# A change to a kernel

A Trainium2 kernel in raw Bass. Each change is traced through the code before it is run; then its result is given, and at the end why.

## The inputs

From the reference program:

~~~python
kernel_name = 'mk_rec_standalone_d1_rec_r8_f6aee1'
~~~

The reference program's inputs, by name, type and shape:

~~~text
r_items: int32 [1024, 50]
r_inputs: int32 [1024, 50]
r_alias_inputs: int32 [1024, 50]
L0_rec_item_features: float32 [12501, 128]
L0_rec_adj_row: int32 [150000]
L0_rec_adj_col: int32 [150000]
L0_rec_adj_val: float32 [150000]
L0_rec_emb: float32 [12501, 128]
L0_rec_w_1: float32 [256, 128]
L0_rec_w_2: float32 [128, 1]
L0_rec_glu1_w: float32 [128, 128]
L0_rec_glu1_b: float32 [128]
L0_rec_glu2_w: float32 [128, 128]
~~~

## The kernel

This version passes the check below. Parts that the changes do not touch are left out, as marked.

~~~python
from contextlib import ExitStack
import numpy as np
import concourse.bass as bass
from concourse import mybir
F32 = mybir.dt.float32
BF16 = mybir.dt.bfloat16
F16 = mybir.dt.float16
I32 = mybir.dt.int32
ALU = mybir.AluOpType
ACT = mybir.ActivationFunctionType
AX = mybir.AxisListType
P = 128
N, D = 12501, 128
E = 150000
EP = 125
EC = E // EP
R = 256
NB = -(-N // R)
NBLK = NB * R // P
FULL, LAST = N // P, N % P
GS = 8
SUB = 10
SC = GS * SUB
CHUNKS = [80, 160, 320, 320, 320]
assert sum(CHUNKS) == EC
W = 4
RING = 4
PW = 5
ROUND = W * RING
PTURN = PW * RING
CAPS = [-(-((EP * c + NB * (P - 1)) // P) // ROUND) * ROUND for c in CHUNKS]
CMAX, CAPMAX = max(CHUNKS), max(CAPS)
TILES = sum(CAPS)
TPAD = TILES + ROUND
TILE0 = [sum(CAPS[:k]) for k in range(len(CAPS) + 1)]
COL0 = [sum(CHUNKS[:k]) for k in range(len(CHUNKS) + 1)]
K = len(CHUNKS)
MID = CAPMAX // 2
LO = 11
COLBITS = 14
QT = -(-CAPMAX // P)
B, L = 1024, 50
ST = B // P
OBW = 512
OB = -(-N // OBW)
OG = 5
SG = 4
SGS = [(l, min(SG, L - l)) for l in range(0, L, SG)]
NG = len(SGS)
GL = 10
PIECES = 7
TR = NBLK // SG
W_K, EPS = 12.0, 1e-12
assert OB == 5 * OG and NBLK % PIECES == 0 and ST % 2 == 0
def build(nc, x, out):
    ctx = ExitStack()
    with ctx:
        def sb(name, shape, dt):
            return ctx.enter_context(nc.sbuf_tensor(name, shape, dt))
        def sem(name):
            return ctx.enter_context(nc.semaphore(name))
        WORDS = 48640
        arena = sb("arena", [P, WORDS], F32)
        top = [0]
        def view(words, shape, dt, at=None, parts=P):
            start = top[0] if at is None else at
            if at is None:
                top[0] += words
            assert start + words <= WORDS, (start, words)
            v = arena[0:parts, start:start + words]
            if dt is not F32:
                v = v.bitcast(dt)
            names = " ".join("abcd"[:len(shape)])
            sizes = {"abcd"[n]: s for n, s in enumerate(shape)}
            if len(shape) > 1:
                v = v.rearrange(f"p ({names}) -> p {names}", **sizes)
            return v
        ACCW = NBLK * D
        acc = view(ACCW, [ACCW], F32)[:, 0:NBLK * D]
        low = top[0]
        rows = view(EC, [EC], I32)
        cols = view(EC, [EC], I32)
        vals = view(EC, [EC], F32)
        CPAD = CMAX + PW
        lo, hi, v1, v2, v3, qf, tf, t0, t1, pk = (view(CPAD, [CPAD], F32 if n < 7 else I32) for n in range(10))
        r1 = view(CMAX, [CMAX], F32)
        binb = view(CMAX // 2, [CMAX], BF16)
        vb = view(CMAX // 2, [CMAX], BF16)
        oh = view(CMAX * NB // 2, [CMAX, NB], BF16)
        GMAX = CMAX // GS
        cnt_w = NB * GMAX
        cnt_at = top[0]
        top[0] += cnt_w
        inc_at = top[0]
        top[0] += cnt_w
        picked = view(2 * GS * NB, [2, GS, NB], F32)
        rst_at = top[0]
        oht = view(2 * PW * CAPMAX // 2, [2, PW, CAPMAX], BF16)
        ohq = view(2 * PW * P // 2, [2, PW, P], BF16)
        ohi = view(2 * PW * 2 * P // 2, [2, PW, 2 * P], F16)
        ohv = view(2 * PW * 3 * P // 2, [2, PW, 3 * P], BF16)
        high = top[0] = max(top[0], low + ACCW + 2 * L * P + (5 * ST + 1) * L)
        idx_s = view(TPAD, [TPAD], I32)
        row_s = view(TPAD, [TPAD], F32)
        val_s = view(TPAD, [TPAD], F32)
        gath = view(RING * W * D, [RING, W, D], F32)
        hot = view(2 * W * R, [2, W, R], F32)
        total = view(ACCW, [ACCW], F32, at=low)
        seq = [view(L * D, [L, D], F32, at=a) for a in (0, low + ACCW)]
        stage = view(2 * OG * OBW, [2, OG * OBW], F32, at=L * D)
        nh_at = low + ACCW + L * D
        nh = view(L * P, [L * P], F32, at=nh_at)
        items_i, alias_i, inputs_i = (view(ST * L, [ST, L], I32, at=nh_at + n * ST * L) for n in range(3))
        wrap = view(ST * L, [ST, L], F32, at=nh_at + 3 * ST * L)
        top[0] = nh_at + L * P
        items_f = view(ST * L, [ST, L], F32)
        alias_f = view(ST * L, [ST, L], F32)
        mask = view(ST * L, [ST, L], F32)
        idx_f = view((ST + 1) * L, [ST + 1, L], F32)
        scrap = view(ST * L, [ST, L], F32)
        assert top[0] <= high
        top[0] = high
        seq_t = view(2 * SG * P, [2, SG * P], F32)
        gate = view(2 * SG * P, [2, SG * P], F32)
# ... lines 125 to 139 left out
        tab = sb("tab", [1, TPAD], I32)
        iring = sb("iring", [P, RING * W], I32)
        idx50 = sb("idx50", [P, 2, L], I32)
        w1a, w1b, g1, g2, g1_t, g2_t = (sb(n, [P, P], F32) for n in ("w1a", "w1b", "g1", "g2", "g1_t", "g2_t"))
# ... lines 144 to 151 left out
        iota_q = sb("iota_q", [P, P], BF16)
        iota_t = sb("iota_t", [P, CAPMAX], BF16)
        iota_r = sb("iota_r", [P, R], F32)
        iota_tq = sb("iota_tq", [P, QT], F32)
# ... lines 156 to 160 left out
        def bank(name):
            return ctx.enter_context(nc.psum_tensor(name, [P, 512], F32))
        ps_idx, ps_val = bank("ps_idx"), bank("ps_val")
        ps_rank = [bank("ps_rank0"), bank("ps_rank1")]
        ps_app = [ctx.enter_context(nc.psum_tensor(f"ps_app{n}", [P, W, R], F32)) for n in range(2)]
        s_rows, s_cols, s_vals = sem("rows_in"), sem("cols_in"), sem("vals_in")
        s_const = sem("constants_made")
        s_cz = sem("constants_cleared")
        s_dve = sem("vector_step")
        s_oh = sem("bins_onehot")
        s_ct = sem("group_counts")
        s_ctc = sem("group_counts_copied")
        s_cum = sem("prefix_counts")
        s_binof = sem("bin_of_tile")
        s_row1 = sem("bin_row_turned")
        s_tab = sem("bin_table_stored")
        s_rank = sem("ranks_summed")
        s_pick = sem("ranks_picked")
        s_pd = sem("perm_onehots")
        s_pa = sem("perm_values")
        s_pm = sem("perm_matmuls")
        s_pz = sem("perm_banks_done")
        s_ev = sem("perm_banks_read")
        s_idx = sem("indices_in_ring")
        s_g = [sem(f"gathered{n}") for n in range(RING)]
        s_hot = sem("rows_onehot")
        s_mm = sem("tile_products")
        s_add = sem("halves_added")
        s_acc = sem("tiles_added")
        s_clear = sem("accumulator_clear")
        s_h1 = sem("layer1_done")
        s_h1w = sem("layer1_stored")
        s_emb = sem("embeddings_in")
        s_out = [sem(f"out_stored{n}") for n in range(2)]
        s_w, s_w2 = sem("weights_in"), sem("weights2_in")
        s_wt, s_wtc = sem("weights_turned"), sem("weights_copied")
        s_sorted = sem("edges_sorted")
# ... lines 198 to 229 left out
        h1 = nc.dram_tensor("h1_rows", [NBLK * P, D], F32, kind="Internal").ap()
        comb = nc.dram_tensor("combined_rows", [NBLK * P, D], F32, kind="Internal").ap()
# ... lines 232 to 235 left out
        ps_score = [ps_app[1][:, 2 * n:2 * n + 2, :].rearrange("p a b -> p (a b)") for n in range(2)]
        def wait(eng, s, value):
            if not isinstance(value, int) or value > 0:
                eng.wait_ge(s, value)
        def session_steps(eng, step):
            step(0, 0, None)
            with eng.Fori(0, (ST - 2) // 2) as i:
                step(2 * i + 1, 1, (i, 0))
                step(2 * i + 2, 0, (i, 1))
            step(ST - 1, 1, ((ST - 2) // 2, 0))
        LASTC = ((ST - 1) // 2, 1)
        def score_block(c, j):
            i, par = c
            n = OB * par + j
            return n % 2, OB * i + n // 2 + 1, j * OBW, min(OBW, N - j * OBW)
        def evacuate_scores(eng, mine, c, j):
# ... lines 252 to 255 left out
            q, m = j // OG, OG * par + j // OG
            eng.wait_ge(s_sc[b], n)
            eng.wait_ge(s_rsc, 2 * i + par + 1)
            eng.wait_ge(s_free, 2 * OG * i + m + 1)
            dst = stage[:, m % 2, (j % OG) * OBW:(j % OG) * OBW + w]
            scale = rsc[:, par:par + 1]
            if mine:
                ins = eng.activation(dst, ps_score[b][:, 0:w], ACT.Copy, scale=scale)
            else:
                ins = eng.tensor_scalar(dst, ps_score[b][:, 0:w], scale, None, ALU.mult)
            ins.then_inc(s_scev[b], 1)
        halves = [c // W for c in CAPS]
        units = [c // PW for c in CHUNKS]
        phases = halves + [TILES // W]
        idx_base = [sum(phases[:n]) + RING * n for n in range(K + 2)]
        hot_base = [sum(phases[:n]) + 2 * n for n in range(K + 2)]
        mm_base = [sum(phases[:n]) for n in range(K + 2)]
        unit_base = [sum(units[:n]) for n in range(K + 1)]
        made_base = [b + n for n, b in enumerate(unit_base)]
        subs = [c // SC for c in CHUNKS]
        sub_base = [sum(subs[:n]) for n in range(K + 1)]
        block = ctx.enter_context(nc.Block())
        def loop(eng, count, body, start=0):
            if count > start:
                with eng.Fori(start, count) as i:
                    body(i)
        def merged(eng, k, apply_turn, perm_turn):
            a = CAPS[k] // ROUND
            p = CHUNKS[k + 1] // PTURN if k + 1 < K else 0
            both = min(a, p)
            def two(i):
                for h in range(RING):
                    apply_turn(k, i, h)
                    perm_turn(k + 1, i, h)
            loop(eng, both, two)
            loop(eng, a, lambda i: [apply_turn(k, i, h) for h in range(RING)], both)
            loop(eng, p, lambda i: [perm_turn(k + 1, i, h) for h in range(RING)], both)
        @block.sync
        def _(sp):
            sp.dma_start(rows[0:EP, :], x["row"].rearrange("(p j) -> p j", p=EP)).then_inc(s_rows, 16)
            sp.dma_start(cols[0:EP, :], x["col"].rearrange("(p j) -> p j", p=EP)).then_inc(s_cols, 16)
            sp.dma_start(vals[0:EP, :], x["val"].rearrange("(p j) -> p j", p=EP)).then_inc(s_vals, 16)
            for t, src in ((w1a, x["w1"][0:P, :]), (w1b, x["w1"][P:2 * P, :]), (g1, x["g1"]), (g2, x["g2"]),
                           (pos, x["emb"][0:L, :]), (w2, x["w2"])):
                sp.dma_start(t[:], src).then_inc(s_w, 16)
            sp.dma_start(gb[:], x["gb"].rearrange("(p a) -> p a", a=1)).then_inc(s_w, 16)
            def load_table(dst, src, s):
                v = dst.rearrange("p (b d) -> p b d", d=D)
                sp.dma_start(v[:, 0:FULL, :], src[0:FULL * P, :].rearrange("(b p) d -> p b d", p=P)).then_inc(s, 16)
                sp.dma_start(v[0:LAST, FULL, :], src[FULL * P:N, :]).then_inc(s, 16)
            sp.wait_ge(s_sorted, 1)
            load_table(total, x["emb"], s_emb)
            for dst, src in ((items_i, "items"), (alias_i, "alias"), (inputs_i, "inputs")):
                sp.dma_start(dst, x[src].rearrange("(t p) l -> p t l", p=P)).then_inc(s_ids, 16)
            sp.wait_ge(s_h1, 1)
            sp.dma_start(h1.rearrange("(b p) d -> p b d", p=P),
                         acc.rearrange("p (b d) -> p b d", d=D)).then_inc(s_h1w, 16)
            sp.wait_ge(s_h1w, 16)
            sp.wait_ge(s_total, 1)
            load_table(acc, x["feat"], s_feat)
            comb_v = comb.rearrange("(b p) d -> p b d", p=P)
            for q in range(PIECES):
                w = NBLK // PIECES
                sp.wait_ge(s_comb, q + 1)
                sp.dma_start(comb_v[:, q * w:q * w + w, :],
                             acc[:, q * w * D:(q + 1) * w * D].rearrange("p (b d) -> p b d", d=D)).then_inc(s_combw, 16)
            sp.sem_inc(s_free, 2)
            def store_scores(c):
                i, par = c
                for q in range(OB // OG):
                    m = OG * par + q
                    j = q * OG + OG - 1
                    n = OB * par + j
                    sp.wait_ge(s_scev[0], OB * i + n // 2 + 1)
                    sp.sem_inc(s_staged, 1)
                    sp.wait_ge(s_scev[1], OB * i + (n + 1) // 2)
                    sp.sem_inc(s_staged, 1)
                    w = min(OG * OBW, N - q * OG * OBW)
                    sp.dma_start(out[bass.ds((2 * i + par) * P, P), q * OG * OBW:q * OG * OBW + w],
                                 stage[:, m % 2, 0:w]).then_inc(s_out[m % 2], 16)
                    sp.wait_ge(s_out[m % 2], 16 * (OG * i + m // 2 + 1))
                    sp.sem_inc(s_free, 1)
            with sp.Fori(0, ST // 2) as i:
                store_scores((i, 0))
                store_scores((i, 1))
        @block.gpsimd
        def _(pool):
            kw = dict(allow_small_or_imprecise_dtypes=True)
            pool.iota(iota_bin[:], [[1, NB]], base=0, channel_multiplier=0, **kw).then_inc(s_const, 1)
            pool.iota(iota_q[:], [[1, P]], base=0, channel_multiplier=0, **kw).then_inc(s_const, 1)
            pool.iota(iota_t[:], [[1, CAPMAX]], base=-MID, channel_multiplier=0, **kw).then_inc(s_const, 1)
            pool.iota(iota_r[:], [[1, R]], base=0, channel_multiplier=0, **kw).then_inc(s_const, 1)
            pool.iota(iota_tq[:], [[P, QT]], base=0, channel_multiplier=1, **kw).then_inc(s_const, 1)
            pool.memset(ones_b[:], 1.0).then_inc(s_cz, 1)
            pool.memset(ones_f[:], 1.0).then_inc(s_cz, 1)
            pool.memset(zero_b[:], 0.0).then_inc(s_cz, 1)
            pool.memset(ident[:], 0.0).then_inc(s_cz, 1)
            pool.wait_ge(s_cz, 4)
            pool.affine_select(out=ident[:], in_=ident[:], compare_op=ALU.not_equal, fill=1.0,
                               base=0, pattern=[[-1, P]], channel_multiplier=1).then_inc(s_const, 1)
            pool.affine_select(out=below[:], in_=ones_b[:], compare_op=ALU.is_ge, fill=0.0,
                               base=-1, pattern=[[1, P]], channel_multiplier=-1).then_inc(s_const, 1)
            for k in range(K + 1):
                table = x["emb"] if k < K else h1
                if k == K:
                    pool.wait_ge(s_h1w, 16)
                def turn(i):
                    for h in range(RING):
                        pool.wait_ge(s_idx, idx_base[k] + i * RING + h + 1)
                        pool.sem_inc(s_cz, 1)
                        for u in range(W):
                            n = h * W + u
                            pool.indirect_dma_start(
                                out=gath[:, h, u, :], out_offset=None, in_=table[:, :],
                                in_offset=bass.IndirectOffsetOnAxis(ap=iring[:, n:n + 1], axis=0),
                            ).then_inc(s_g[h], 16)
                loop(pool, phases[k] // RING, turn)
            pool.wait_ge(s_combw, 16 * PIECES)
            with pool.Fori(0, ST // 2) as i:
                for par in range(2):
                    pool.wait_ge(s_sidx, 2 * i + par + 1)
                    pool.sem_inc(s_cz, 1)
                    for l in range(L):
                        pool.indirect_dma_start(
                            out=seq[par][:, l, :], out_offset=None, in_=comb[:, :],
                            in_offset=bass.IndirectOffsetOnAxis(ap=idx50[:, par, l:l + 1], axis=0),
                        ).then_inc(s_seq[par][l // GL], 16)
        CONSTS = 7
        @block.vector
        def _(dve):
            steps = [0]
            def link(ins):
                steps[0] = steps[0] + 1
                ins.then_inc(s_dve, 1)
                dve.wait_ge(s_dve, steps[0])
            def prep(k):
# ... lines 392 to 400 left out
                link(dve.scalar_tensor_tensor(out=pk[e, 0:c], in0=t1[e, 0:c], scalar=float(1 << COLBITS),
                                              in1=cols[e, at], op0=ALU.mult, op1=ALU.add))
                link(dve.tensor_scalar(t0[e, 0:c], pk[e, 0:c], (1 << LO) - 1, None, ALU.bitwise_and))
                link(dve.tensor_scalar(t1[e, 0:c], pk[e, 0:c], LO, None, ALU.arith_shift_right))
# ... lines 405 to 409 left out
                dve.tensor_copy(v1[e, 0:c], vb[e, 0:c])
                link(dve.tensor_tensor(r1[e, 0:c], vals[e, at], vb[e, 0:c], ALU.subtract))
                link(dve.tensor_copy(vb[e, 0:c], r1[e, 0:c]))
                dve.tensor_copy(v2[e, 0:c], vb[e, 0:c])
                link(dve.tensor_tensor(v3[e, 0:c], r1[e, 0:c], vb[e, 0:c], ALU.subtract))
            def rank(k):
                c, e = CHUNKS[k], slice(0, EP)
                G = c // GS
                cnt = view(cnt_w, [cnt_w], F32, at=cnt_at)[:, 0:NB * G]
                inc = view(cnt_w, [cnt_w], F32, at=inc_at)[:, 0:NB * G]
                rst = view(cnt_w, [cnt_w], F32, at=rst_at)[:, 0:NB * G]
                cnt3, inc3, rst3 = (v.rearrange("p (b g) -> p b g", g=G) for v in (cnt, inc, rst))
                def onehot(i):
                    at = bass.ds(i * SC, SC)
                    dve.tensor_tensor(oh[e, at, :], binb[e, at].unsqueeze(2).to_broadcast([EP, SC, NB]),
                                      iota_bin[e, :].unsqueeze(1).to_broadcast([EP, SC, NB]),
                                      ALU.is_equal).then_inc(s_oh, 1)
                loop(dve, subs[k], onehot)
                link(dve.memset(rst, 1.0))
                link(dve.memset(rst3[:, :, 0:1], 0.0))
                dve.wait_ge(s_ctc, 1 + sub_base[k + 1])
                link(dve.tensor_tensor_scan(inc, rst, cnt, 0.0, ALU.mult, ALU.add))
                link(dve.tensor_scalar(tiles_i[:].unsqueeze(2), inc3[:, :, G - 1:G], float(P - 1), None, ALU.add))
                link(dve.tensor_scalar(tiles_i[:], tiles_i[:], 7, None, ALU.arith_shift_right))
                link(dve.tensor_copy(tiles_f[:], tiles_i[:]))
                link(dve.tensor_tensor_scan(tiles_inc[:], ones_f[:, 0:NB], tiles_f[:], 0.0, ALU.mult, ALU.add))
                link(dve.tensor_tensor(base[:], tiles_inc[:], tiles_f[:], ALU.subtract))
                link(dve.tensor_scalar(base[:], base[:], float(P), None, ALU.mult))
                link(dve.tensor_tensor(inc, inc, cnt, ALU.subtract))
                dve.tensor_tensor(cnt3, inc3, base[:].unsqueeze(2).to_broadcast([P, NB, G]),
                                  ALU.add).then_inc(s_cum, 1)
                link(dve.tensor_tensor(past[:], iota_tq[:].unsqueeze(2).to_broadcast([P, QT, NB - 1]),
                                       tiles_inc[:, 0:NB - 1].unsqueeze(1).to_broadcast([P, QT, NB - 1]),
                                       ALU.is_ge))
                link(dve.tensor_reduce(bin_of[:], past[:], AX.X, ALU.add))
                dve.tensor_scalar(bin_of[:], bin_of[:], float(R), None, ALU.mult).then_inc(s_binof, 1)
                dve.wait_ge(s_row1, k + 1)
                dve.tensor_copy(tab[0:1, TILE0[k]:TILE0[k + 1]], ps_rank[1][0:1, 0:CAPS[k]]).then_inc(s_tab, 1)
                def sub_batch(i):
                    for g in range(SUB):
                        n = g % 2
                        dve.wait_ge(s_rank, sub_base[k] * SUB + i * SUB + g + 1)
                        ins = dve.tensor_tensor(
                            picked[e, n], ps_rank[n][e, 0:GS * NB].rearrange("p (s b) -> p s b", b=NB),
                            oh[e, bass.ds(i * SC + g * GS, GS), :], ALU.mult)
                        ins.then_inc(s_pick, 1)
                        dve.wait_ge(s_pick, 2 + sub_base[k] * SUB + i * SUB + g + 1)
                        dve.tensor_reduce(r1[e, bass.ds(i * SC + g * GS, GS)], picked[e, n], AX.X, ALU.add)
                loop(dve, subs[k], sub_batch)
                link(dve.memset(picked[0:1, 0, 0, 0:1], 0.0))
                link(dve.tensor_copy(pk[e, 0:c], r1[e, 0:c]))
                link(dve.tensor_scalar(t0[e, 0:c], pk[e, 0:c], 7, None, ALU.arith_shift_right))
                link(dve.tensor_scalar(t1[e, 0:c], pk[e, 0:c], P - 1, None, ALU.bitwise_and))
                dve.tensor_scalar(tf[e, 0:c], t0[e, 0:c], float(-MID), None, ALU.add)
                link(dve.tensor_copy(qf[e, 0:c], t1[e, 0:c]))
            def make_unit(at0, n, cap):
                e = slice(0, EP)
                for u in range(PW):
                    at = bass.ds(at0 + u, 1)
                    dve.tensor_scalar(ohq[e, n, u, :], iota_q[e, :], qf[e, at], None, ALU.is_equal)
                    dve.tensor_scalar(ohi[e, n, u, 0:P], iota_q[e, :], qf[e, at], lo[e, at],
                                      ALU.is_equal, ALU.mult)
                    ins = dve.tensor_scalar(oht[e, n, u, 0:cap], iota_t[e, 0:cap], tf[e, at], None,
                                            ALU.is_equal)
                ins.then_inc(s_pd, 1)
            def start_perm(k):
                wait(dve, s_pd, made_base[k])
                make_unit(0, 0, CAPS[k])
            def perm_turn(k, i, h):
                dve.wait_ge(s_pm, unit_base[k] + i * RING + h + 1)
                make_unit(i * PTURN + (h + 1) * PW, 1 - h % 2, CAPS[k])
            def evacuate(k):
                cap, at = CAPS[k], slice(TILE0[k], TILE0[k + 1])
                dve.wait_ge(s_pz, k + 1)
                word = arena[:, cnt_at:cnt_at + cap].bitcast(I32)
                part = arena[:, inc_at:inc_at + cap].bitcast(I32)
                link(dve.tensor_scalar(word, ps_idx[:, 0:cap], 64.0, None, ALU.mult))
                link(dve.tensor_scalar(idx_s[:, at], word, (1 << COLBITS) - 1, None, ALU.bitwise_and))
                link(dve.tensor_scalar(part, word, COLBITS, None, ALU.arith_shift_right))
                link(dve.tensor_copy(row_s[:, at], part))
                link(dve.tensor_copy(val_s[:, at], ps_val[:, 0:cap]))
                link(dve.memset(picked[0:1, 0, 0, 0:1], 0.0))
                dve.sem_inc(s_ev, 1)
            def fill(t, h):
                dve.tensor_copy(iring[:, h * W:h * W + W], idx_s[:, bass.ds(t, W)]).then_inc(s_idx, 1)
            def make_hot(t, n, u):
                at = bass.ds(t, 1)
                return dve.tensor_scalar(hot[:, n, u, :], iota_r[:], row_s[:, at], val_s[:, at],
                                         ALU.is_equal, ALU.mult)
            def start_apply(k):
                first = TILE0[k] if k < K else 0
                if k:
                    dve.wait_ge(s_idx, idx_base[k])
                    dve.wait_ge(s_hot, hot_base[k])
                for h in range(RING):
                    fill(first + h * W, h)
                for n in range(2):
                    for u in range(W):
                        ins = make_hot(first + n * W + u, n, u)
                    ins.then_inc(s_hot, 1)
            regs = [[dve.alloc_register(f"bin_{h}_{u}") for u in range(W)] for h in range(RING)]
            def apply_turn(k, i, h):
                n = h % 2
                first = TILE0[k] if k < K else 0
                t = i * ROUND + (first + h * W)
                done = mm_base[k] * W
                dve.load(regs[h], tab[0:1, bass.ds(t, W)])
                offs = [dve.snap(r, min_val=0, max_val=(NB - 1) * R) for r in regs[h]]
                dve.wait_ge(s_mm, mm_base[k] + i * RING + h + 1)
                fill(t + ROUND, h)
                for u in range(W):
                    part = target(k)[:, bass.ds(offs[u], R)]
                    dve.wait_ge(s_acc, 1 + done + i * ROUND + h * W + u)
                    ins = dve.tensor_tensor(part, part, ps_app[n][:, u, :], ALU.add)
                    ins.then_inc(s_acc, 1)
                    last = make_hot(t + 2 * W + u, n, u)
                last.then_inc(s_hot, 1)
                dve.wait_ge(s_acc, 1 + done + i * ROUND + h * W + W)
                dve.sem_inc(s_add, 1)
            def target(k):
                return acc if k < K else total
            for v in (lo, qf, tf):
                link(dve.memset(v[0:EP, :], 0.0))
            link(dve.memset(acc, 0.0))
            link(dve.memset(idx_s, 0))
            link(dve.memset(row_s, 0.0))
            link(dve.memset(val_s, 0.0))
            link(dve.memset(tab[:], 0))
            dve.sem_inc(s_acc, 1)
            dve.sem_inc(s_add, 2)
            dve.sem_inc(s_pick, 2)
            dve.wait_ge(s_const, CONSTS)
            prep(0)
            rank(0)
            start_perm(0)
            loop(dve, CHUNKS[0] // PTURN, lambda i: [perm_turn(0, i, h) for h in range(RING)])
            evacuate(0)
            for k in range(K):
# ... lines 548 to 559 left out
            dve.wait_ge(s_emb, 32)
            dve.tensor_tensor(total, total, acc, ALU.add).then_inc(s_total, 1)
            dve.wait_ge(s_ids, 48)
            link(dve.tensor_copy(items_f, items_i))
# ... lines 564 to 574 left out
            def select(i):
                dve.wait_ge(s_sel, ST * i + 1)
                for t in range(ST):
                    dve.scalar_tensor_tensor(out=scrap[:, t, :], in0=iota_r[:, 0:L], scalar=alias_f[:, t, bass.ds(i, 1)],
                                             in1=items_f[:, t, :], op0=ALU.is_equal, op1=ALU.mult,
                                             accum_out=idx_f[:, t, bass.ds(i, 1)]).then_inc(s_sel, 1)
            loop(dve, L, lambda i: [select(i), [apply_turn(K, i, h) for h in range(RING)]])
            loop(dve, phases[K] // RING, lambda i: [apply_turn(K, i, h) for h in range(RING)], L)
# ... lines 583 to 585 left out
            for q in range(PIECES):
                at = slice(q * w, q * w + w)
                dve.scalar_tensor_tensor(out=acc[:, at], in0=total[:, at], scalar=1.0 / 3, in1=acc[:, at],
                                         op0=ALU.mult, op1=ALU.add).then_inc(s_comb, 1)
            def fill_session(t, par):
                dve.tensor_copy(idx50[:, par, :], idx_f[:, t, :] if isinstance(t, int) else
                                idx_f[:, bass.ds(t, 1), :].rearrange("p a l -> p (a l)")).then_inc(s_sidx, 1)
            fill_session(0, 0)
            dve.wait_ge(s_combw, 16 * PIECES)
# ... lines 595 to 600 left out
            def scale_rows(first, count, n, r):
                wait(dve, s_turned, r - 1)
                dve.tensor_tensor(turn_in[:, n, 0:count, :], total3[:, bass.ds(first, count), :],
                                  row_n[:, bass.ds(first, count)].unsqueeze(2).to_broadcast([P, count, D]),
                                  ALU.mult).then_inc(s_scaled, 1)
            scale_rows(0, SG, 0, 0)
            scale_rows(SG, SG, 1, 1)
            def scale_two(i):
                for n in range(2):
                    scale_rows(i * 2 * SG + n * SG, SG, n, 2 * i + n)
            loop(dve, TR // 2, scale_two, 1)
            scale_rows(TR * SG, NBLK - TR * SG, 0, TR)
            def session(t, par, c):
                for g, (l0, wl) in enumerate(SGS):
                    n = (par * NG + g) % 2
                    dve.wait_ge(s_tr, t * NG + g + 1)
                    wait(dve, s_m1, t * NG + g - 1)
                    dve.tensor_copy(seq_t[:, n, 0:wl * P], ps_turn[n][:, 0:wl * P]).then_inc(s_seqt, 1)
                    for l in range(l0, l0 + wl):
                        m = mask[:, bass.ds(t, 1), l]
                        if l == 0:
                            ins = dve.tensor_scalar(hs, seq[par][:, l, :], m, None, ALU.mult)
                        else:
                            ins = dve.scalar_tensor_tensor(out=hs, in0=seq[par][:, l, :], scalar=m, in1=hs,
                                                           op0=ALU.mult, op1=ALU.add)
                        link(ins)
                    if c:
                        for j in (2 * g, 2 * g + 1):
                            if j < OB:
                                evacuate_scores(dve, 0, c, j)
                wait(dve, s_ht, t)
                dve.tensor_scalar(hs_n, hs, cinv[:, bass.ds(t, 1)], None, ALU.mult).then_inc(s_hsn, 1)
                dve.wait_ge(s_bt, t * NG + NG)
                link(dve.tensor_tensor(beta, ps_beta, mask[:, bass.ds(t, 1), :].rearrange("p a l -> p (a l)"), ALU.mult))
                for l in range(L):
                    b = beta[:, l:l + 1]
                    if l == 0:
                        ins = dve.tensor_scalar(sess, seq[par][:, l, :], b, None, ALU.mult)
                    else:
                        ins = dve.scalar_tensor_tensor(out=sess, in0=seq[par][:, l, :], scalar=b, in1=sess,
                                                       op0=ALU.mult, op1=ALU.add)
                    link(ins)
                dve.sem_inc(s_sess, 1)
                fill_session(t + 2, par) if not (isinstance(t, int) and t + 2 > ST) else None
                dve.scalar_tensor_tensor(out=sess_sq, in0=sess, scalar=1.0, in1=sess, op0=ALU.mult, op1=ALU.mult,
                                         accum_out=ss[:, par:par + 1]).then_inc(s_ss, 1)
                dve.wait_ge(s_root, t + 1)
                link(dve.tensor_scalar(rsc[:, par:par + 1], root[:, par:par + 1], EPS, None, ALU.max))
                link(dve.reciprocal(rsc[:, par:par + 1], rsc[:, par:par + 1]))
                link(dve.tensor_scalar(rsc[:, par:par + 1], rsc[:, par:par + 1], W_K, None, ALU.mult))
                dve.sem_inc(s_rsc, 1)
            per = 2 * L + 1 + 3
            first = steps[0]
            def step(t, par, c):
                steps[0] = first + t * per
                session(t, par, c)
            session_steps(dve, step)
            steps[0] = first + ST * per
            for j in range(OB):
                evacuate_scores(dve, 0, LASTC, j)
        @block.tensor
        def _(pe):
            pe.wait_ge(s_const, CONSTS)
            pe.sem_inc(s_pm, 1)
            pe.wait_ge(s_w, 16 * 7)
            pe.transpose(ps_app[0][:, 0, 0:P], g1[:], ident[:])
            pe.transpose(ps_app[0][:, 0, P:2 * P], g2[:], ident[:])
            pe.transpose(ps_app[0][:, 1, 0:L], pos[:], ident[0:L, 0:L]).then_inc(s_wt, 1)
            pe.wait_ge(s_wtc, 3)
            pe.matmul(ps_app[0][:, 1, L:2 * L], w1a[:], pos_t[:], start=True, stop=True).then_inc(s_wt, 1)
            pe.wait_ge(s_wtc, 4)
            def rank(k):
                c = CHUNKS[k]
                G = c // GS
                cnt3 = view(cnt_w, [cnt_w], F32, at=cnt_at)[:, 0:NB * G].rearrange("p (b g) -> p b g", g=G)
                pe.wait_ge(s_pick, 2 + sub_base[k] * SUB)
                def counts(i):
                    pe.wait_ge(s_oh, sub_base[k] + i + 1)
                    pe.wait_ge(s_ctc, 1 + sub_base[k] + i)
                    o = oh[0:EP, bass.ds(i * SC, SC), :].rearrange("p (g s) b -> p g s b", s=GS)
                    for s in range(GS):
                        ins = pe.matmul(ps_rank[0][:, 0:SUB * NB], ones_b[0:EP, :], o[:, :, s, :],
                                        start=(s == 0), stop=(s == GS - 1))
                    ins.then_inc(s_ct, 1)
                loop(pe, subs[k], counts)
                pe.wait_ge(s_binof, k + 1)
                for q in range(-(-CAPS[k] // P)):
                    w = min(P, CAPS[k] - q * P)
                    ins = pe.matmul(ps_rank[1][0:1, q * P:q * P + w], bin_of[:, q:q + 1], ident[:, 0:w],
                                    start=True, stop=True)
# ... lines 691 to 693 left out
                def sub_batch(i):
                    for g in range(SUB):
                        n = g % 2
                        pe.wait_ge(s_pick, sub_base[k] * SUB + i * SUB + g + 1)
                        dst = ps_rank[n][0:EP, 0:GS * NB]
                        pe.matmul(dst, below[0:EP, 0:EP], oh[0:EP, bass.ds(i * SC + g * GS, GS), :],
                                  start=True, stop=False)
                        for s in range(GS - 1):
                            col = oh[0:EP, bass.ds(i * SC + g * GS + s, 1), :]
                            pe.matmul(ps_rank[n][0:EP, (s + 1) * NB:GS * NB], ones_b[0:EP, 0:EP],
                                      col.to_broadcast([EP, GS - 1 - s, NB]), start=False, stop=False)
                        cum = cnt3[0:1, :, bass.ds(i * SUB + g, 1)].rearrange("p b g -> p g b")
                        pe.matmul(dst, ones_f[0:1, 0:EP], cum.to_broadcast([1, GS, NB]),
                                  start=False, stop=True).then_inc(s_rank, 1)
                loop(pe, subs[k], sub_batch)
            def open_banks(k):
                if k:
                    pe.wait_ge(s_ev, k)
                for b in (ps_idx, ps_val):
                    pe.matmul(b[:, 0:CAPS[k]], zero_b[:, :], iota_t[:, 0:CAPS[k]], start=True, stop=False,
                              skip_group_check=True)
            def perm_turn(k, i, h):
                n, cap = h % 2, CAPS[k]
                pe.wait_ge(s_pa, unit_base[k] + i * RING + h + 1)
                for u in range(PW):
                    o = oht[0:EP, n, u, 0:cap]
                    for m in range(2):
                        pe.matmul(ps_idx[:, 0:cap], ohi[0:EP, n, u, m * P:m * P + P], o,
                                  start=False, stop=False, skip_group_check=True)
                    for m in range(3):
                        ins = pe.matmul(ps_val[:, 0:cap], ohv[0:EP, n, u, m * P:m * P + P], o,
                                        start=False, stop=False, skip_group_check=True)
                ins.then_inc(s_pm, 1)
            def close_banks(k):
                for b in (ps_idx, ps_val):
                    ins = pe.matmul(b[:, 0:CAPS[k]], zero_b[:, :], iota_t[:, 0:CAPS[k]], start=False, stop=True,
                                    skip_group_check=True)
                ins.then_inc(s_pz, 1)
            def apply_turn(k, i, h):
                n = h % 2
                used = mm_base[k] // RING * 64
                pe.wait_ge(s_hot, hot_base[k] + i * RING + h + 1)
                pe.wait_ge(s_g[h], used + i * 64 + 64)
                pe.wait_ge(s_add, mm_base[k] + i * RING + h + 1)
                for u in range(W):
                    for r in range(R // P):
                        ins = pe.matmul(ps_app[n][:, u, r * P:r * P + P], hot[:, n, u, r * P:r * P + P],
                                        gath[:, h, u, :], start=True, stop=True)
                ins.then_inc(s_mm, 1)
            rank(0)
            open_banks(0)
            loop(pe, CHUNKS[0] // PTURN, lambda i: [perm_turn(0, i, h) for h in range(RING)])
            close_banks(0)
            for k in range(K):
# ... lines 748 to 751 left out
                if k + 1 < K:
                    close_banks(k + 1)
            loop(pe, phases[K] // RING, lambda i: [apply_turn(K, i, h) for h in range(RING)])
            def turn_rows(count, n, r):
                pe.wait_ge(s_scaled, r + 1)
                wait(pe, s_norm, r - 1)
                for b in range(count):
                    ins = pe.transpose(ps_turn[n][:, b * P:b * P + P], turn_in[:, n, b, :], ident[:])
                ins.then_inc(s_turned, 1)
# ... lines 761 to 765 left out
            def scores(c, j):
                i, par = c
                b, n, at, w = score_block(c, j)
                if j == 0:
                    pe.wait_ge(s_sstc, 2 * i + par + 1)
                wait(pe, s_scev[b], n - 1)
                pe.matmul(ps_score[b][:, 0:w], sess_t[:, par, :], total[:, at:at + w],
                          start=True, stop=True).then_inc(s_sc[b], 1)
            def session(t, par, c):
                half = t // 2 if isinstance(t, int) else c[0] + (1 - par)
                def hidden(g):
                    l0, wl = SGS[g]
                    pe.wait_ge(s_seqt, t * NG + g + 1)
                    wait(pe, s_psm, t * 2 * NG + g - 1)
                    pe.matmul(ps_hid[g % 2][:, 0:wl * P], w1b[:], seq_t[:, (par * NG + g) % 2, 0:wl * P],
                              start=True, stop=True).then_inc(s_m1, 1)
                for g, (l0, wl) in enumerate(SGS):
                    n = (par * NG + g) % 2
                    wait(pe, s_seqt, t * NG + g - 1)
                    for l in range(l0, l0 + wl):
                        if l % GL == 0:
# ... lines 787 to 799 left out
                def gates(g):
                    l0, wl = SGS[g]
                    pe.wait_ge(s_psm, t * 2 * NG + NG + g + 1)
                    n = (par * NG + g) % 2
                    for l in range(l0, l0 + wl):
                        ins = pe.matmul(ps_beta[:, l:l + 1], gate[:, n, (l - l0) * P:(l - l0 + 1) * P], w2[:],
                                        start=True, stop=True)
                    ins.then_inc(s_bt, 1)
                for g, (l0, wl) in enumerate(SGS):
                    use = NG + g
                    pe.wait_ge(s_psm, t * 2 * NG + max(g + 1, use - 1))
# ... lines 811 to 817 left out
                pe.wait_ge(s_sess, t + 1)
                pe.transpose(ps_sess, sess, ident[:]).then_inc(s_sst, 1)
            session_steps(pe, session)
            for j in range(OB):
                scores(LASTC, j)
        @block.scalar
        def _(act):
            act.sem_inc(s_ctc, 1)
            def counts(k):
                G = CHUNKS[k] // GS
                cnt3 = view(cnt_w, [cnt_w], F32, at=cnt_at)[:, 0:NB * G].rearrange("p (b g) -> p b g", g=G)
                def copy(i):
                    act.wait_ge(s_ct, sub_base[k] + i + 1)
                    act.activation(cnt3[:, :, bass.ds(i * SUB, SUB)],
                                   ps_rank[0][:, 0:SUB * NB].rearrange("p (g b) -> p b g", b=NB),
                                   ACT.Copy).then_inc(s_ctc, 1)
                loop(act, subs[k], copy)
            def perm_turn(k, i, h):
                n, e = h % 2, slice(0, EP)
                act.wait_ge(s_pd, made_base[k] + i * RING + h + 1)
                for u in range(PW):
                    at = bass.ds(i * PTURN + h * PW + u, 1)
                    act.activation(ohi[e, n, u, P:2 * P], ohq[e, n, u, :], ACT.Copy, scale=hi[e, at])
                    for m, v in enumerate((v1, v2, v3)):
                        ins = act.activation(ohv[e, n, u, m * P:m * P + P], ohq[e, n, u, :], ACT.Copy,
                                             scale=v[e, at])
                ins.then_inc(s_pa, 1)
            act.wait_ge(s_wt, 1)
            act.activation(g1_t[:], ps_app[0][:, 0, 0:P], ACT.Copy).then_inc(s_wtc, 1)
            act.activation(g2_t[:], ps_app[0][:, 0, P:2 * P], ACT.Copy).then_inc(s_wtc, 1)
            act.activation(pos_t[:], ps_app[0][:, 1, 0:L], ACT.Copy).then_inc(s_wtc, 1)
            act.wait_ge(s_wt, 2)
            act.activation(pos_w[:], ps_app[0][:, 1, L:2 * L], ACT.Copy).then_inc(s_wtc, 1)
            for k in range(K):
                counts(k)
                loop(act, CHUNKS[k] // PTURN, lambda i: [perm_turn(k, i, h) for h in range(RING)])
            act.wait_ge(s_comb, PIECES)
            total3 = total.rearrange("p (b d) -> p b d", d=D)
            act.sem_inc(s_rss, 1)
            def squares(i):
                act.wait_ge(s_rss, i + 1)
                act.activation(square, total3[:, bass.ds(i, 1), :].rearrange("p a d -> p (a d)"), ACT.Square,
                               accum_out=row_ss[:, bass.ds(i, 1)]).then_inc(s_rss, 1)
            loop(act, NBLK, squares)
            act.wait_ge(s_rss, NBLK + 1)
            act.activation(row_n[:], row_ss[:], ACT.Sqrt).then_inc(s_rroot, 1)
            def place(first, count, n, r):
                act.wait_ge(s_turned, r + 1)
                act.activation(total[:, bass.ds(first * P, count * P)], ps_turn[n][:, 0:count * P],
                               ACT.Copy).then_inc(s_norm, 1)
            loop(act, TR // 2, lambda i: [place(i * 2 * SG + n * SG, SG, n, 2 * i + n) for n in range(2)])
            place(TR * SG, NBLK - TR * SG, 0, TR)
            def session(t, par, c):
                for g, (l0, wl) in enumerate(SGS):
                    act.wait_ge(s_m1, t * NG + g + 1)
                    for l in range(l0, l0 + wl):
# ... lines 874 to 881 left out
                act.activation(hs_t, ps_mean, ACT.Copy).then_inc(s_htc, 1)
                for g, (l0, wl) in enumerate(SGS):
                    act.wait_ge(s_z, t * NG + g + 1)
                    wait(act, s_bt, t * NG + g - 1)
                    act.activation(gate[:, (par * NG + g) % 2, 0:wl * P], ps_hid[(NG + g) % 2][:, 0:wl * P],
                                   ACT.Sigmoid, bias=gb[:]).then_inc(s_psm, 1)
# ... lines 888 to 894 left out
_INS = {"items": "r_items", "inputs": "r_inputs", "alias": "r_alias_inputs", "feat": "L0_rec_item_features",
        "row": "L0_rec_adj_row", "col": "L0_rec_adj_col", "val": "L0_rec_adj_val", "emb": "L0_rec_emb",
        "w1": "L0_rec_w_1", "w2": "L0_rec_w_2", "g1": "L0_rec_glu1_w", "gb": "L0_rec_glu1_b", "g2": "L0_rec_glu2_w"}
def kernel(**inputs):
# ... lines 899 to 902 left out
    for name, full in _INS.items():
        a = np.ascontiguousarray(inputs[full])
        arrays[f"in_{name}"] = a
        x[name] = nc.dram_tensor(f"in_{name}", a.shape, mybir.dt.from_np(a.dtype), kind="ExternalInput").ap()
    out = nc.dram_tensor("scores", (B, N), F32, kind="ExternalOutput").ap()
# ... lines 908 to 911 left out
~~~

## The check

Each version is built for the chip and then run in the instruction-level simulator with its race detector on. The run must end, and the outputs must be finite and agree with the reference within bounds. A version can fail by a data race, a semaphore race, a deadlock, NaN or inf, wrong values, a read of memory that it has not written, or a refusal by the build. The simulator fills memory that was never written with NaN and refuses most reads of bytes that still belong to an earlier tile.

## Change 1, to the kernel above

~~~diff
--- before.py
+++ after.py
@@ -26,6 +26,7 @@
 W = 4
 RING = 4
 PW = 5
+AHEAD = 2
 ROUND = W * RING
 PTURN = PW * RING
 CAPS = [-(-((EP * c + NB * (P - 1)) // P) // ROUND) * ROUND for c in CHUNKS]
@@ -81,24 +82,22 @@
         rows = view(EC, [EC], I32)
         cols = view(EC, [EC], I32)
         vals = view(EC, [EC], F32)
-        CPAD = CMAX + PW
+        CPAD = CMAX + AHEAD * PW
         lo, hi, v1, v2, v3, qf, tf, t0, t1, pk = (view(CPAD, [CPAD], F32 if n < 7 else I32) for n in range(10))
         r1 = view(CMAX, [CMAX], F32)
         binb = view(CMAX // 2, [CMAX], BF16)
         vb = view(CMAX // 2, [CMAX], BF16)
         oh = view(CMAX * NB // 2, [CMAX, NB], BF16)
         GMAX = CMAX // GS
+        cnt_at = top[0]
         cnt_w = NB * GMAX
-        cnt_at = top[0]
-        top[0] += cnt_w
-        inc_at = top[0]
-        top[0] += cnt_w
-        picked = view(2 * GS * NB, [2, GS, NB], F32)
-        rst_at = top[0]
-        oht = view(2 * PW * CAPMAX // 2, [2, PW, CAPMAX], BF16)
-        ohq = view(2 * PW * P // 2, [2, PW, P], BF16)
-        ohi = view(2 * PW * 2 * P // 2, [2, PW, 2 * P], F16)
-        ohv = view(2 * PW * 3 * P // 2, [2, PW, 3 * P], BF16)
+        oht = view(RING * PW * CAPMAX // 2, [RING, PW, CAPMAX], BF16)
+        ohq = view(RING * PW * P // 2, [RING, PW, P], BF16)
+        ohi = view(RING * PW * 2 * P // 2, [RING, PW, 2 * P], F16)
+        ohv = view(RING * PW * 3 * P // 2, [RING, PW, 3 * P], BF16)
+        inc_at, rst_at = cnt_at + cnt_w, cnt_at + 2 * cnt_w
+        picked = view(2 * GS * NB, [2, GS, NB], F32, at=cnt_at + 3 * cnt_w)
+        assert cnt_at + 3 * cnt_w + 2 * GS * NB <= top[0]
         high = top[0] = max(top[0], low + ACCW + 2 * L * P + (5 * ST + 1) * L)
         idx_s = view(TPAD, [TPAD], I32)
         row_s = view(TPAD, [TPAD], F32)
@@ -176,6 +175,7 @@
         s_tab = sem("bin_table_stored")
         s_rank = sem("ranks_summed")
         s_pick = sem("ranks_picked")
+        s_ranked = sem("ranks_stored")
         s_pd = sem("perm_onehots")
         s_pa = sem("perm_values")
         s_pm = sem("perm_matmuls")
@@ -271,7 +271,7 @@
         hot_base = [sum(phases[:n]) + 2 * n for n in range(K + 2)]
         mm_base = [sum(phases[:n]) for n in range(K + 2)]
         unit_base = [sum(units[:n]) for n in range(K + 1)]
-        made_base = [b + n for n, b in enumerate(unit_base)]
+        made_base = [b + AHEAD * n for n, b in enumerate(unit_base)]
         subs = [c // SC for c in CHUNKS]
         sub_base = [sum(subs[:n]) for n in range(K + 1)]
         block = ctx.enter_context(nc.Block())
@@ -454,9 +454,10 @@
                             oh[e, bass.ds(i * SC + g * GS, GS), :], ALU.mult)
                         ins.then_inc(s_pick, 1)
                         dve.wait_ge(s_pick, 2 + sub_base[k] * SUB + i * SUB + g + 1)
-                        dve.tensor_reduce(r1[e, bass.ds(i * SC + g * GS, GS)], picked[e, n], AX.X, ALU.add)
+                        dve.tensor_reduce(r1[e, bass.ds(i * SC + g * GS, GS)], picked[e, n], AX.X,
+                                          ALU.add).then_inc(s_ranked, 1)
                 loop(dve, subs[k], sub_batch)
-                link(dve.memset(picked[0:1, 0, 0, 0:1], 0.0))
+                dve.wait_ge(s_ranked, sub_base[k + 1] * SUB)
                 link(dve.tensor_copy(pk[e, 0:c], r1[e, 0:c]))
                 link(dve.tensor_scalar(t0[e, 0:c], pk[e, 0:c], 7, None, ALU.arith_shift_right))
                 link(dve.tensor_scalar(t1[e, 0:c], pk[e, 0:c], P - 1, None, ALU.bitwise_and))
@@ -473,14 +474,15 @@
                                             ALU.is_equal)
                 ins.then_inc(s_pd, 1)
             def start_perm(k):
-                wait(dve, s_pd, made_base[k])
-                make_unit(0, 0, CAPS[k])
+                for n in range(AHEAD):
+                    make_unit(n * PW, n, CAPS[k])
             def perm_turn(k, i, h):
                 dve.wait_ge(s_pm, unit_base[k] + i * RING + h + 1)
-                make_unit(i * PTURN + (h + 1) * PW, 1 - h % 2, CAPS[k])
+                make_unit(i * PTURN + (h + AHEAD) * PW, (h + AHEAD) % RING, CAPS[k])
             def evacuate(k):
                 cap, at = CAPS[k], slice(TILE0[k], TILE0[k + 1])
                 dve.wait_ge(s_pz, k + 1)
+                dve.wait_ge(s_pd, made_base[k + 1])
                 word = arena[:, cnt_at:cnt_at + cap].bitcast(I32)
                 part = arena[:, inc_at:inc_at + cap].bitcast(I32)
                 link(dve.tensor_scalar(word, ps_idx[:, 0:cap], 64.0, None, ALU.mult))
@@ -488,7 +490,6 @@
                 link(dve.tensor_scalar(part, word, COLBITS, None, ALU.arith_shift_right))
                 link(dve.tensor_copy(row_s[:, at], part))
                 link(dve.tensor_copy(val_s[:, at], ps_val[:, 0:cap]))
-                link(dve.memset(picked[0:1, 0, 0, 0:1], 0.0))
                 dve.sem_inc(s_ev, 1)
             def fill(t, h):
                 dve.tensor_copy(iring[:, h * W:h * W + W], idx_s[:, bass.ds(t, W)]).then_inc(s_idx, 1)
@@ -661,7 +662,7 @@
         @block.tensor
         def _(pe):
             pe.wait_ge(s_const, CONSTS)
-            pe.sem_inc(s_pm, 1)
+            pe.sem_inc(s_pm, RING - AHEAD)
             pe.wait_ge(s_w, 16 * 7)
             pe.transpose(ps_app[0][:, 0, 0:P], g1[:], ident[:])
             pe.transpose(ps_app[0][:, 0, P:2 * P], g2[:], ident[:])
@@ -713,7 +714,7 @@
                     pe.matmul(b[:, 0:CAPS[k]], zero_b[:, :], iota_t[:, 0:CAPS[k]], start=True, stop=False,
                               skip_group_check=True)
             def perm_turn(k, i, h):
-                n, cap = h % 2, CAPS[k]
+                n, cap = h, CAPS[k]
                 pe.wait_ge(s_pa, unit_base[k] + i * RING + h + 1)
                 for u in range(PW):
                     o = oht[0:EP, n, u, 0:cap]
@@ -833,7 +834,7 @@
                                    ACT.Copy).then_inc(s_ctc, 1)
                 loop(act, subs[k], copy)
             def perm_turn(k, i, h):
-                n, e = h % 2, slice(0, EP)
+                n, e = h, slice(0, EP)
                 act.wait_ge(s_pd, made_base[k] + i * RING + h + 1)
                 for u in range(PW):
                     at = bass.ds(i * PTURN + h * PW + u, 1)
~~~

### Trace

1. Hunks in order.
 - `AHEAD = 2` is new.
 - `CPAD` becomes `CMAX + AHEAD * PW` for lo, hi, v1..v3, qf, tf, t0, t1, pk.
 - `oht`, `ohq`, `ohi`, `ohv` grow from 2 to RING slots. cnt, inc, rst and picked now lie over them.
 - `s_ranked` is new.
 - `made_base` counts AHEAD extra units per chunk.
 - The picking `tensor_reduce` increments `s_ranked`, and a wait replaces the linked memset of `picked`.
 - `start_perm` makes two units and loses its `s_pd` wait. `perm_turn` makes unit h+2 in slot (h+2)%4.
 - `evacuate` gains a wait on `s_pd` and loses its memset.
 - PE's first `s_pm` increment becomes 2. PE and ACT take slot h.

2. Sizes. NB=49, NBLK=98, ACCW=12544, CAPS=[128,208,368,368,368]. From low=12544: rows, cols and vals reach 16144, ten views of 330 reach 19444, r1 19764, binb and vb 20084, oh 27924. So cnt_at=27924. oht takes 3680 (to 31604), ohq 1280 (32884), ohi 2560 (35444), ohv 3840 (39284). The other argument of max is 12544+12544+12800+2050=39938, which is larger, so `high` is 39938. The old layout also ended below 39938, so everything after `high` keeps its address. The new assert needs 3*1960+784=6664 words, below 11360. Space is settled.

3. Overlays: cnt 27924–29884 (oht slots 0–2), inc 29884–31844 (oht slots 2–3 and ohq), rst 31844–33804 (ohq, ohi), picked 33804–34588 (ohi slots 1–2). Two directions need an order: rank(k) to perm(k), and perm(k) to evacuate(k) and rank(k+1).

4. Can `start_perm(k)` overwrite cnt while PE still reads it as `cum`? The last reader is the matmul with `.then_inc(s_rank, 1)`. DVE waits `s_rank` up to sub_base[k+1]*SUB inside sub_batch; for k=0 that is 10, for k=1 30. Every cum read has finished by then. ACT's writes to cnt were met by `dve.wait_ge(s_ctc, 1 + sub_base[k + 1])`. rst is last read by the linked scan; inc is last read by the `s_cum` instruction, which precedes many linked ones on the same FIFO engine. That direction is ordered.

5. Does the new fence replace the memset? r1 and picked are handled by `tensor_reduce(...).then_inc(s_ranked, 1)`, ten per sub-batch. subs=[1,2,4,4,4], so after k=0 the value is 10 and the wait is 10; after k=4 both are 150. The wait is for the full count, so r1 has landed before `tensor_copy(pk, r1)`, and the last picked read is over before ohi is written. The skill's "VectorE: DVE Perf Modes" says the DRAIN does not make a same-engine read-after-write safe; a semaphore does, and this one is attached to the reducing instruction itself. `steps[0]` merely counts fewer links, all of them outside loops, so `s_dve` remains consistent and `per` still holds.

6. Slot reuse. Unit j=4i+h+2 goes to slot j%4, last used by unit j-4. DVE waits `s_pm` for unit_base+4i+h+1. PE starts with 2, so that value means 4i+h-1 units done, units 0 to 4i+h-2 = j-4. First trip, i=0: h=0 waits 1 and writes unit 2, h=1 waits 2 and writes unit 3, h=2 waits 3 (unit 0 done) and writes slot 0. Middle trip, i=2, h=1: waits 10, unit 7 done, writes unit 11 in slot 3. Last of k=0, i=3, h=3: waits 16, unit 13 done, writes unit 17 in slot 1. Unit 13 sits in slot 1, so this agrees. PE's completion of a unit implies that ACT finished reading ohq, through `s_pa`.

7. Do ACT and PE find the right slot? Unit 4i+h is in slot h, because unit j of a chunk goes to slot j%4. ACT waits `made_base[k] + i*RING + h + 1`. Chunk 0 makes 2+16=18 units and made_base[1]=16+2=18; ACT's unit 0 of chunk 1 needs 19, the first made by start_perm(1). No leftover increment can meet it. ohq and ohi writes precede the oht instruction that carries the increment, on a strict FIFO engine.

8. Columns of the surplus units. The last starts at c+5 and reads to c+9; CPAD=330 covers 320+9. lo, qf and tf are cleared over their whole width by `link(dve.memset(v[0:EP, :], 0.0))`, and chunks never shrink, so those bytes are written. hi and v1..v3 are read only by ACT, below c. No NaN source here.

9. Does evacuate(k) tread on live slots? `word` occupies 27924 onward and `part` 29884 onward, at most 368 words each. `wait_ge(s_pz, k + 1)` follows all of PE's perm matmuls, and so ACT's work too. The surplus units 16 and 17 have no consumer, so `s_pz` does not cover them; `wait_ge(s_pd, made_base[k + 1])` does: 18 for k=0, 52 for k=1 (18+2+32), and made_base[2]=48+4=52. The writes have landed.

10. ACT's counts(k+1) now write over oht slots. Could they hit DVE's surplus writes or `word`? ACT needs `s_ct`, PE's counts need `s_oh`, and DVE issues the onehots only after evacuate(k), whose steps are linked. PE's oht reads end before its own later counts matmuls. The chain closes. rst memset over ohq and ohi, and picked over ohi, come after the same `s_pz`.

11. The dropped wait in `start_perm`: its earlier purpose, surplus unit before fresh unit in slot 0, is now met in evacuate of the previous chunk. For k=0 made_base is 0, so there was no wait. Making unit 1 as well needs slot 1 free; PE's last reader of it was finished at `s_pz`.

12. The memset removed from evacuate: each instruction before it is linked, so idx_s, row_s, val_s and the PSUM reads are complete before `sem_inc(s_ev, 1)`. The later sync loads into `total` (12544–25088, over qf, tf, lo) and the items at 31488 (over oht/ohq) could meet a surplus unit; the made_base[5] wait precedes sorting's end. Where `s_sorted` is raised is left out (548–559).

13. Deadlock? In merged, DVE's perm_turn waits for PE's unit 4i+h-2, which PE handles at an earlier turn; one more unit of slack than before. The new waits in evacuate and rank are on increments DVE has already issued. No cycle is seen.

14. Weighing. The left-out part of prep, PE rank lines 691–693 and 548–559 are not guessed at. The riskiest access is the surplus unit's write to oht against `word` and ACT's cnt; `dve.wait_ge(s_pd, made_base[k + 1])` closes it. Next is `start_perm` over cnt, closed by the `s_rank` waits. No fault was found, so the forecast is a pass.

Verdict before the run: it passes the check (chance of passing: 90 in 100).

### Result

The version passed the check.

## Why change 1 passed

A near version failed with a data race:

~~~text
RaceCondition: Single-core race (core 0)
READ(arena) without proper synchronization with prior op WRITE(arena) which is DVE instruction #58, but this READ is only synchronized with DVE instructions through #57.
Prior Instruction I-1170 : DVE TensorReduce wait:S[ranks_picked]>=12 out=[dt.float32@arena_set+19516:[[48640, 125], [1, 8]]] in=[dt.float32@arena_set+34196:[[48640, 125], [49, 8], [1, 49]]] op=AluOpType.add axis=AxisListType.X 
Current Instruction I-1173 : DVE TensorCopy out=[dt.int32@arena_set+19114:[[48640, 125], [1, 80]]] in=[dt.float32@arena_set+19444:[[48640, 125], [1, 80]]]  update:S[vector_step]++1
~~~

From that version to this one:

~~~diff
--- before.py
+++ after.py
@@ -176,4 +176,5 @@
         s_rank = sem("ranks_summed")
         s_pick = sem("ranks_picked")
+        s_ranked = sem("ranks_stored")
         s_pd = sem("perm_onehots")
         s_pa = sem("perm_values")
@@ -454,6 +455,8 @@
                         ins.then_inc(s_pick, 1)
                         dve.wait_ge(s_pick, 2 + sub_base[k] * SUB + i * SUB + g + 1)
-                        dve.tensor_reduce(r1[e, bass.ds(i * SC + g * GS, GS)], picked[e, n], AX.X, ALU.add)
+                        dve.tensor_reduce(r1[e, bass.ds(i * SC + g * GS, GS)], picked[e, n], AX.X,
+                                          ALU.add).then_inc(s_ranked, 1)
                 loop(dve, subs[k], sub_batch)
+                dve.wait_ge(s_ranked, sub_base[k + 1] * SUB)
                 link(dve.tensor_copy(pk[e, 0:c], r1[e, 0:c]))
                 link(dve.tensor_scalar(t0[e, 0:c], pk[e, 0:c], 7, None, ALU.arith_shift_right))
~~~

The easiest place to break was the hand-over from the ranking loop to the code after it. The change removes `link(dve.memset(picked[0:1, 0, 0, 0:1], 0.0))`, a linked instruction between the last reduce and `tensor_copy(pk[e, 0:c], r1[e, 0:c])`. It also lays `picked` over `ohi`.

The near version's message names the pair. The prior `TensorReduce` I-1170 writes eight words of r1 at 19516, columns 72 to 79 of a view starting at 19444. The current `TensorCopy` I-1173 reads 80 words from 19444. It is ordered only through DVE #57, while the reduce is #58. The reduce there waited `ranks_picked` >= 12 but incremented nothing.

Here the reduce carries `.then_inc(s_ranked, 1)` and `dve.wait_ge(s_ranked, sub_base[k + 1] * SUB)` stands before the copy: 10 for chunk 0, 150 after chunk 4. Only reduces raise `s_ranked`, so that value means all have completed, and their reads of `picked` end before `ohi` is written.

The deciding rule is from the skill ("VectorE: DVE Perf Modes"): a DRAIN does not make a same-engine read-after-write safe; a semaphore does. The message agrees. The surplus units are closed separately by `dve.wait_ge(s_pd, made_base[k + 1])`; no run of a version without that line is shown.

On a chip. No chip run of this version is shown, and a pass in the simulator leaves that open.

The trace in hindsight. The forecast was right. Step 5 decided it: it found that the removed memset is replaced by a full-count wait fed by the reduce itself, 10 after chunk 0 and 150 after chunk 4, and the near version failed on exactly that pair. The addresses of steps 2 and 3 agree with the message: r1 begins at 19444, and 34196 is `picked` at 33804 plus one half of 392. Step 10's claim that the onehots come only after evacuate(k) is printed for k = 0, but rests on left-out lines for later chunks, as does `s_sorted` in step 12. The pass settles both doubts for the simulator only.

To carry over. When a change drops a dummy instruction that stood between a loop's last write and its reader on the Vector engine, check that the last writer itself or a later compute instruction of that engine carries an increment and that the reader waits for the full count, or that an explicit drain stands between them, also before the freed scratch is overlaid.
